# A change to a kernel

A Trainium2 kernel in raw Bass. Each change is traced through the code before it is run; then its result is given, and at the end why.

## The inputs

From the reference program:

~~~python
kernel_name = 'mk_perceiver_d2_seqx_r2_bd2e25'
~~~

The reference program's inputs, by name, type and shape:

~~~text
x: float32 [8, 64, 512]
ctx_768: float32 [8, 1601, 384]
mask_BxS_bf1: bool [8, 64]
mask_BxS2_bf1: bool [8, 1601]
L0_xattn_Wq: float32 [512, 512]
L0_xattn_Wk: float32 [384, 512]
L0_xattn_Wv: float32 [384, 512]
L0_xattn_Wout: float32 [512, 512]
L0_xattn_bout: float32 [512]
L0_attn_Wq: float32 [512, 512]
L0_attn_Wk: float32 [512, 512]
L0_attn_Wv: float32 [512, 512]
L0_ffn_router_weight: float32 [8, 512]
L0_ffn_router_bias: float32 [8]
L0_ffn_gate_up_proj: float32 [8, 512, 1024]
L0_ffn_gate_up_bias: float32 [8, 1024]
L0_ffn_down_proj: float32 [8, 512, 512]
L0_ffn_down_bias: float32 [8, 512]
L1_xattn_Wq: float32 [512, 128]
L1_xattn_Wk: float32 [384, 128]
L1_xattn_Wv: float32 [384, 512]
L1_xattn_W_film_in: float32 [512, 1024]
L1_xattn_b_film_in: float32 [1024]
L1_xattn_W_film_out: float32 [512, 1024]
L1_xattn_b_film_out: float32 [1024]
L1_xattn_g_norm_in: float32 [512]
L1_xattn_b_norm_in: float32 [512]
L1_xattn_g_norm_out: float32 [512]
L1_xattn_b_norm_out: float32 [512]
L1_xattn_g_ffn: float32 [512]
L1_xattn_b_ffn: float32 [512]
L1_xattn_W1: float32 [512, 2048]
L1_xattn_b1: float32 [2048]
L1_xattn_W2: float32 [2048, 512]
L1_xattn_b2: float32 [512]
L1_xattn_log_dt: float32 [512]
L1_xattn_A_re: float32 [512, 64]
L1_xattn_A_im: float32 [512, 64]
L1_xattn_C_re: float32 [512, 64]
L1_xattn_C_im: float32 [512, 64]
L1_xattn_D_skip: float32 [512]
L1_xattn_mod_gate: float32 []
L1_attn_Q: float32 [64, 512, 16]
L1_attn_K: float32 [64, 512, 16]
L1_attn_V: float32 [64, 512, 16]
L1_attn_W: float32 [512, 64, 16]
L1_ffn_W1: float32 [8, 512, 2048]
L1_ffn_b1: float32 [8, 2048]
L1_ffn_W2: float32 [8, 2048, 512]
L1_ffn_b2: float32 [8, 512]
L1_ffn_gate_W: float32 [512, 8]
L1_ffn_shared_W: float32 [512, 512]
L1_ffn_shared_b: float32 [512]
L1_ffn_gamma: float32 [512]
L1_ffn_beta: float32 [512]
~~~

## The kernel

This version passes the check below. Parts that the changes do not touch are left out, as marked.

~~~python
import math
from contextlib import ExitStack
from itertools import accumulate
import numpy as np
import concourse.bass as bass
from concourse import mybir
F32 = mybir.dt.float32
F32R = mybir.dt.float32r
U8 = mybir.dt.uint8
ALU = mybir.AluOpType
ACT = mybir.ActivationFunctionType
AXIS = mybir.AxisListType
P = 128
B, S, D = 8, 64, 512
TOK = B * S
TT = TOK // P
KC = D // P
# ... lines 18 to 23 left out
PAIR = 2
NEG = -1e30
IDLE = 14
EXPERTS = 8
KEPT = 2
TILES = 2 * EXPERTS
PI = math.pi
class Core:
    def __init__(self, nc, ctx):
        self.nc, self.ctx = nc, ctx
# ... lines 34 to 39 stand in the diff
        made = [self.nc.alloc_semaphore(name=f"{stage}_{n}") for n in names.split()]
        ctx.callback(self.left_over.extend, made)
        return made
# ... lines 43 to 50 left out
def bcast(v, parts=P):
    return v.partition_broadcast(parts)
class Norm:
    def __init__(self, core, ctx, name, src, normed, gamma=None, beta=None, side="left"):
        self.core, self.src, self.normed, self.gamma, self.beta = core, src, normed, gamma, beta
        self.stats = core.sb(ctx, f"{name}_stats", [P, TT, 6], side=side)
        self.mv = core.sb(ctx, f"{name}_mv", [P, TT, 2], side=side)
        self.var = core.sb(ctx, f"{name}_var", [P, TT], side=side)
        self.half = core.sb(ctx, f"{name}_half", [P, TT], side=side)
        self.rstd = core.sb(ctx, f"{name}_rstd", [P, TT], side=side)
        self.stats_ready, self.mv_ready, self.rstd_ready, self.normed_ready = core.sems(
            ctx, name, "stats_ready mv_ready rstd_ready normed_ready")
        self.steps = 1 + (gamma is not None) + (beta is not None)
# ... lines 64 to 72 left out
    def inverse_deviation(self, pool):
        G = self.core.nc.gpsimd
        G.memset(self.half[:, :], -0.5).then_inc(self.rstd_ready, 1)
        for n in range(TT // 2):
            part = slice(2 * n, 2 * n + 2)
# ... lines 78 to 82 left out
        V, normed = self.core.nc.vector, self.normed
# ... lines 84 to 97 left out
        V = self.core.nc.vector
# ... lines 99 to 125 left out
def norm_stage(core, name, src, normed, normed_t, ident, gamma=None, beta=None, out=None, ahead=None):
# ... lines 127 to 162 left out
def cross_attention_L0(core, normalise, hold, x, xn, xt, k, ident, w):
    nc = core.nc
    H, DH = 8, 64
    with ExitStack() as ctx:
# ... lines 167 to 205 left out
        R = H // 2
        PARTS = ((0, 0), (1, 0), (0, 1))
# ... lines 208 to 213 left out
        def turned(u, g):
# ... lines 215 to 309 left out
        with ExitStack() as c2:
# ... lines 311 to 321 left out
            with nc.Block() as block:
# ... lines 323 to 496 left out
                def _(act):
                    def exponent(u):
# ... lines 499 to 501 left out
                        nc.scalar.activation(pr[:, 0:GR * 400].rearrange("p (g n) -> p g n", g=GR), s_ps[:, :, 0:400], ACT.Exp,
                                             bias=nmax[:, u % 2:u % 2 + 1])
                        nc.scalar.activation(pr[:, GR * 400:CTX], s_ps[:, GR - 1, 400:401], ACT.Exp,
                                             bias=nmax[:, u % 2:u % 2 + 1]).then_inc(exp_ready, 1)
# ... lines 506 to 546 left out
        with ExitStack() as c2:
# ... lines 548 to 551 left out
            y_ps = core.pb(c2, "x0_y_ps", [P, TT, 512])
            wout_in, bout_in, a_ready, at_ready, y_ready, xb_ready, x_ready = core.sems(
# ... lines 554 to 608 left out
class SelfWeights:
    def __init__(self, core, ctx, w):
        self.w = w
        self.wqk = core.sb(ctx, "s0_wqk", [P, 2, KC, D], side="right")
        self.wv = core.sb(ctx, "s0_wv", [P, KC, D], side="right")
        self.tables = core.sb(ctx, "s0_tables", [P, 2, KC // 2, TOK], side="right")
        self.mask = core.sb(ctx, "s0_mask", [P, P], side="right")
        self.in_q, self.in_k, self.in_v, self.in_tab, self.in_mask = core.sems(ctx, "s0l", "in_q in_k in_v in_tab in_mask")
# ... lines 617 to 624 left out
def self_attention_L0(core, x, xn, ident, weights, norm, sent, back):
    nc = core.nc
    HALF = KC // 2
    PARTS = ((0, 0), (1, 0), (0, 1))
# ... lines 629 to 631 left out
    with ExitStack() as ctx:
# ... lines 633 to 646 left out
        qk_ready, prod_ready, rot_ready, v_ready, v_copied, s_ready, sm_ready, max_ready, exp_ready, inv_ready, p_ready, pt_ready, y_ready = \
# ... lines 648 to 652 left out
        def part(n, p):
            m = ORDER[n % KC]
            return qks[:, p, n // KC, :, m * P:(m + 1) * P]
        with nc.Block() as block:
# ... lines 657 to 713 left out
            def _(dve):
                V = nc.vector
                def weight_low(n):
                    dve.wait_ge(wh_ready, n + 1)
                    V.tensor_tensor(part(n, 1), tile(n), part(n, 0).bitcast(F32), ALU.subtract).then_inc(wl_ready, 1)
# ... lines 719 to 760 left out
            def _(act):
                def weight_high(n):
                    if n % KC == 0:
                        act.wait_ge((in_q, in_k)[n // KC], 16)
                    nc.scalar.copy(part(n, 0), tile(n)).then_inc(wh_ready, 1)
# ... lines 766 to 772 left out
                for c in range(KC):
                    nc.scalar.copy(vs[:, 0, c, :], wv[:, c, :]).then_inc(vh_ready, 1)
                def copy_value(t):
                    act.wait_ge(v_ready, t + 1)
                    nc.scalar.copy(v[:, t, :], ps[:, t, :]).then_inc(v_copied, 1)
# ... lines 778 to 784 left out
                for t in range(TT):
# ... lines 786 to 788 left out
                    nc.scalar.copy(pt[:, t, :], ps[:, KC + t, P:2 * P]).then_inc(pt_ready, 1)
class Mixture:
    def __init__(self, core, ctx, name, route_w, route_b, w):
        E = EXPERTS
        self.route_w, self.route_b, self.w = route_w, route_b, w
        self.wr = core.sb(ctx, f"{name}_wr", [P, KC, E])
        self.br = core.sb(ctx, f"{name}_br", [P, E]) if route_b is not None else None
        self.before = core.sb(ctx, f"{name}_before", [P, P])
        self.numbers = core.sb(ctx, f"{name}_numbers", [P, P])
        self.gate = core.sb(ctx, f"{name}_gate", [P, TT, E])
        self.count = core.sb(ctx, f"{name}_count", [1, E], mybir.dt.int32)
        self.share = core.sb(ctx, f"{name}_share", [P, KEPT, TT])
        self.row = core.sb(ctx, f"{name}_row", [P, KEPT, TT], mybir.dt.uint32)
        self.w_in, self.before_in = core.sems(ctx, f"{name}w", "w_in before_in")
        self.w_loads = 16 if route_b is None else 32
    def load(self, sp):
        sp.dma_start(self.wr[:, :, :], self.route_w.rearrange("(c p) n -> p c n", p=P)).then_inc(self.w_in, 16)
        if self.route_b is not None:
            sp.dma_start(self.br[:, :], bcast(self.route_b)).then_inc(self.w_in, 16)
# ... lines 808 to 825 stand in the diff
    def bias(self, e):
        return self.b2[:, e if self.keep else e % PAIR, :]
    def bias_in(self, e):
        return (self.c_in[0], 16) if self.keep else (self.c_in[e % PAIR], (e // PAIR + 1) * 16)
    def load_up(self, sp, e):
# ... lines 831 to 847 stand in the diff
        sp.dma_start(self.ws[:, :, :], self.w["L1_ffn_shared_W"].rearrange("(c p) n -> p c n", p=P)).then_inc(self.w_in, 16)
        for n, k in enumerate(("L1_ffn_shared_b", "L1_ffn_gamma", "L1_ffn_beta")):
            sp.dma_start(self.rows[:, n, :], bcast(self.w[k])).then_inc(self.w_in, 16)
def experts(core, name, x, xn, xt, acc, chosen, weights, shared, hidden, gated, normalise, sent, back, out, begun=None):
    nc = core.nc
    E = EXPERTS
    ALPHA, LIMIT = 1.702, 7.0
    FILL, TAKEN = -3.0e38, -3.3e38
# ... lines 856 to 862 stand in the diff
    STEPS = 2 * PER + 2
    MORE = P if gated else S
    BLOCKS = P // MORE
    TURNS = (TILES - 1) * BLOCKS
# ... lines 867 to 872 stand in the diff
        pb = core.sb(ctx, f"{name}_pb", [P, TT, E])
        rep = core.sb(ctx, f"{name}_rep", [P, TT, 2 * E])
# ... lines 875 to 885 left out
        place = core.sb(ctx, f"{name}_place", [P, KEPT, TT, E])
        row = core.sb(ctx, f"{name}_row_f", [P, KEPT, TT])
        back_row = core.sb(ctx, f"{name}_back_row", [P, KEPT, TT], mybir.dt.uint32)
# ... lines 889 to 893 left out
        ones = core.sb(ctx, f"{name}_ones", [P, P])
        xr = core.sb(ctx, f"{name}_xr", [P, D])
# ... lines 896 to 902 stand in the diff
        ps = core.pb(ctx, f"{name}_ps", [P, 8, 512])
        tps = ps[:, 0:TT, :].rearrange("p t (c n) -> p t c n", c=KC)
# ... lines 905 to 908 left out
        u_ps = ps[:, 4:6, :].rearrange("p g (n m) -> p g n m", m=P)
        x_ps = ps[:, 6, :].rearrange("p (c n) -> p c n", c=KC)
        y_ps = ps[:, 7, :]
        ur_ps = ht_ps = ps[:, 4:6, :]
        t_ready, xt_ready, l_ready, steps, exp_ready, gate_ready, picked_ready, taken_ready, c_ready, \
            count_ready, padded_ready, n_ready, o_ready, ones_ready, hot_ready, row_ready, rows_sent, most_ready = core.sems(
                ctx, f"{name}r", "t_ready xt_ready l_ready steps exp_ready gate_ready picked_ready taken_ready "
                "c_ready count_ready padded_ready n_ready o_ready ones_ready hot_ready row_ready rows_sent most_ready")
        x_in, x_ready, xg_ready, up_ready, h_ready, down_ready, y_ready, y_out, all_out, w1_free, w2_free, half_taken, bias_added, \
            parts, sig_ready, back_in0, back_in1, back_in2, back_in3, sum_ready = core.sems(
                ctx, name, "x_in x_ready xg_ready up_ready h_ready down_ready y_ready y_out all_out w1_free w2_free half_taken "
                "bias_added parts sig_ready back_in0 back_in1 back_in2 back_in3 sum_ready")
        s_ready, b_ready, g_ready, half_ready, shifted, x_done, x_out = core.sems(
            ctx, f"{name}s", "s_ready b_ready g_ready half_ready shifted x_done x_out")
# ... lines 923 to 931 stand in the diff
            engine.reg_mov(own, 1)
# ... lines 933 to 939 left out
            def one_more(e):
                if e == FINAL:
# ... lines 942 to 962 left out
        with nc.Block() as block:
# ... lines 964 to 992 left out
            def _(pe):
# ... lines 994 to 1052 left out
                if shared:
# ... lines 1054 to 1058 left out
                    last.then_inc(x_ready, 1)
                def down(e, g):
# ... lines 1061 to 1066 stand in the diff
                        for a in range(UPS):
                            for m in range(KC):
                                last = nc.tensor.matmul(u_ps[:, g % 2, a * PER + n, :],
# ... lines 1070 to 1075 left out
                def spread(t, q):
                    pe.wait_ge(y_ready, t)
# ... lines 1078 to 1080 left out
                def gated_turn(e, t, fresh, q=1):
                    first = fresh and e == 0
                    if fresh:
                        pe.wait_ge(w1_in[e % PAIR], (e // PAIR + 1) * 16)
                    pe.wait_ge(xg_ready, t + 1)
                    if not first:
                        pe.wait_ge(h_ready, t * NG - 1)
# ... lines 1088 to 1090 left out
                    if not first:
                        pe.wait_ge(h_ready, t * NG)
                        before = e - 1 if fresh else e
                        down(before, NG - 1).then_inc(down_ready, 1)
                        if fresh:
                            pe.drain().then_inc(w2_free, 1)
                    if fresh:
                        pe.wait_ge(w2_in[e % PAIR], (e // PAIR + 1) * 16)
                    for g in range(1, NG):
                        if not (first and g < 2):
                            pe.wait_ge(h_ready, t * NG + (g - 1))
# ... lines 1102 to 1107 left out
                        if g == 1 and not first:
                            pe.wait_ge(y_ready, t)
                            if e == FINAL and not fresh:
                                spread(t, q - 1)
                        pe.wait_ge(h_ready, t * NG + g)
                        down(e, g - 1)
                def fresh_turn(e, t):
                    pe.wait_ge(w1_in[e % PAIR], (e // PAIR + 1) * 16)
# ... lines 1116 to 1121 left out
                    if e:
                        pe.wait_ge(y_ready, t)
# ... lines 1124 to 1133 stand in the diff
                            pe.wait_ge(x_in, (t + 1) * 16)
                            turn_rows()
                    last.then_inc(down_ready, 1)
                def more_turn(e, t, n, q):
                    pe.wait_ge(xg_ready, t + 1)
                    for p in range(2):
                        for m in range(KC):
                            for half in range(2):
                                lo = half * S
                                last = nc.tensor.matmul(ur_ps[lo:lo + S, p, :], xg[:, m, 0:S],
                                                        w1[:, e % PAIR, m, (2 * p + half) * 512:(2 * p + half + 1) * 512],
                                                        start=(m == 0), stop=(m == KC - 1))
                        last.then_inc(up_ready, NG // 2)
# ... lines 1147 to 1163 stand in the diff
                                                            w2[:, e % PAIR, (2 * p + half) * KC + c, q * (D // 2):(q + 1) * (D // 2)],
                                                            start=(p + c + half == 0), stop=(p == 1 and c == KC - 1 and half == 1))
                    last.then_inc(down_ready, 1)
                if gated:
                    t, q = turns(pe, lambda e, t, row: gated_turn(e, t, True), lambda e, t, n, row, q: gated_turn(e, t, False, q))
                    pe.wait_ge(h_ready, t * NG)
                    down(FINAL, NG - 1).then_inc(down_ready, 1)
# ... lines 1171 to 1174 left out
            def _(dve):
# ... lines 1176 to 1182 left out
                def take_common(t):
                    dve.wait_ge(s_ready, t + 1)
                    V.tensor_tensor(acc[:, t, :], s_ps[:, t, :], shared.rows[:, 0, :], ALU.add).then_inc(b_ready, 1)
# ... lines 1186 to 1290 left out
                def take(t, e):
                    dve.wait_ge(down_ready, t)
                    dve.wait_ge(y_out, t * 16)
                    dve.wait_ge(*weights.bias_in(e))
                    V.tensor_tensor(y[:, :], y_ps, weights.bias(e), ALU.add).then_inc(y_ready, 1)
# ... lines 1296 to 1311 left out
                def add_rows():
                    for r in range(TT):
                        dve.wait_ge(back_in[r], KEPT * 16)
                        for k in range(KEPT):
                            if k:
                                dve.wait_ge(sum_ready, KEPT * r + k)
                            V.scalar_tensor_tensor(acc[:, r, :], yg[:, k, r, :], chosen.share[:, k, r:r + 1], acc[:, r, :],
                                                   ALU.mult, ALU.add).then_inc(sum_ready, 1)
                def gated_turn(e, t, fresh, q=1):
                    if fresh:
                        dve.wait_ge(b1_in[e % PAIR], (e // PAIR + 1) * 16)
                    for g in range(NG):
# ... lines 1324 to 1333 left out
                        dve.wait_ge(parts, done + 2 * PER)
                        V.tensor_scalar(tmp[:, 2, :, :], tmp[:, 1, :, :], -LIMIT, 1.0, ALU.max, ALU.add).then_inc(parts, 1)
                        dve.wait_ge(parts, done + (2 * PER + 1))
# ... lines 1337 to 1339 left out
                        V.tensor_tensor(h[:, g * PER:(g + 1) * PER, :], tmp[:, 2, :, :], tmp[:, 3, :, :],
                                        ALU.mult).then_inc(h_ready, 1)
                        if g == 0 and not (fresh and e == 0):
                            take(t, e - 1 if fresh else e)
                        if g == NG - 1 and e == FINAL:
                            if fresh:
                                first_hot()
                            else:
                                add_final(q - 1)
# ... lines 1349 to 1365 stand in the diff
                        rows, columns = slice(half * S, (half + 1) * S), slice(half * (D // 2), (half + 1) * (D // 2))
                        to = y[0:S, columns] if e == FINAL else y[rows, 0:D // 2]
                        V.tensor_tensor(to, y_ps[rows, 0:D // 2], weights.bias(e)[rows, columns], ALU.add
                                        ).then_inc(half_taken if half == 0 else y_ready, 1)
# ... lines 1370 to 1378 stand in the diff
                    add_rows()
                else:
                    t, q = turns(dve, lambda e, t, row: fresh_turn(e, t), lambda e, t, n, row, q: more_turn(e, t, n, q))
                dve.wait_ge(sum_ready, KEPT * TT)
                add_final(q)
                for r in range(TT):
                    if shared:
# ... lines 1386 to 1390 left out
                        V.scalar_tensor_tensor(xn[:, r, :], acc[:, r, :], last_norm.mv[:, r, 0:1], shared.rows[:, 1, :],
                                               ALU.subtract, ALU.mult).then_inc(shifted, 1)
# ... lines 1393 to 1399 left out
            def _(act):
                for t in range(TT):
                    act.wait_ge(t_ready, t + 1)
                    nc.scalar.copy(xt[:, :, t * P:(t + 1) * P], tps[:, t, :, :]).then_inc(xt_ready, 1)
# ... lines 1404 to 1408 left out
                nc.scalar.copy(chosen.count[0:1, :], g_ps).then_inc(count_ready, 1)
                def load_rows(row):
                    act.dma_start(xr[:, :], sent[bass.ds(row * MORE, P), :]).then_inc(x_in, 16)
                def copy_rows(t, source=x_ps):
                    act.wait_ge(x_ready, t + 1)
                    nc.scalar.copy(xg[:, :, :], source[:, :, :]).then_inc(xg_ready, 1)
# ... lines 1415 to 1417 left out
                def store(t, row):
                    act.wait_ge(y_ready, t)
                    act.dma_start(back[bass.ds(row * MORE, P), :], y[:, :]).then_inc(y_out, 16)
                def gated_turn(e, t, fresh):
# ... lines 1422 to 1425 left out
                    for g in range(NG):
                        if g == NG - 1:
                            copy_rows(t + 1)
                        act.wait_ge(parts, (t * NG + g) * STEPS + PER)
                        nc.scalar.activation(tmp[:, 3, :, :], tmp[:, 0, :, :], ACT.Sigmoid, scale=ALPHA).then_inc(sig_ready, 1)
                        if g == 0 and not first and (fresh or e != FINAL):
# ... lines 1432 to 1448 stand in the diff
                    if e != FINAL:
                        store(t + 1, row)
                def more_turn(e, t, n, row):
# ... lines 1452 to 1459 stand in the diff
                        act.dma_start(back[bass.ds(row * MORE, S), :].rearrange("r (h n) -> h r n", h=2), y[:, 0:D // 2]).then_inc(y_out, 16)
                act.sem_inc(y_out, 16)
                copy_rows(0, first_ps)
                if shared:
                    for t in range(TT):
                        act.wait_ge(b_ready, t + 1)
                        nc.scalar.activation(acc[:, t, :], acc[:, t, :], ACT.Gelu).then_inc(g_ready, 1)
                if gated:
# ... lines 1468 to 1471 left out
            def _(pool):
# ... lines 1473 to 1484 left out
                for r in range(TT):
                    for k in range(KEPT):
# ... lines 1487 to 1489 left out
                if shared:
                    last_norm.inverse_deviation(pool)
def moe_L0(core, x, xn, xt, w, sent, back):
# ... lines 1493 to 1507 stand in the diff
    def __init__(self, core, ctx, w, x, xn):
        self.w = w
        self.xs = core.sb(ctx, "s1_xs", [P, 2, KC, TOK], F32R)
        self.ws = core.sb(ctx, "s1_ws", [P, self.R, 2, KC, P], F32R)
        self.norm = BlockNorm(core, ctx, "n8", x, xn)
        self.norm.place_shift(core, ctx, "n8")
        self.wqk = core.sb(ctx, "s1_wqk", [P, 2, KC, 1024])
        self.in_q, self.in_k = core.sems(ctx, "s1w", "in_q in_k")
# ... lines 1516 to 1521 left out
def self_attention_L1(core, x, ident, w, weights, norm):
    nc = core.nc
    H, DH = 16, 64
    HC = H * DH // P
    G = 4
    NG = H // G
    U = TT * NG
    AHEAD = 3
    R = weights.R
    PARTS = ((0, 0), (1, 0), (0, 1))
    q_scale = math.sqrt(DH / D) ** 2 / DH
    z_scale = math.sqrt(DH / D) * math.sqrt(D / DH) / H
    with ExitStack() as ctx:
# ... lines 1535 to 1547 left out
        in_v, in_m, in_z, wh_ready, wl_ready, vh_ready, vl_ready, p_ready, p_used, s_ready, sm_ready, max_ready, exp_ready, inv_ready, norm_ready, t_ready, \
            pt_ready, y_ready, yh_ready, yl_ready, zh_ready, zl_ready, z_ready, z_used = core.sems(
# ... lines 1550 to 1563 left out
        with nc.Block() as block:
# ... lines 1565 to 1651 left out
            def _(act):
                def weight_high(n):
                    if n % HC == 0:
                        act.wait_ge((in_q, in_k)[n // HC], 16)
                    act.wait_ge(p_ready, n - R + 1)
                    nc.scalar.copy(ws[:, n % R, 0, :, :], tile(n)).then_inc(wh_ready, 1)
# ... lines 1658 to 1712 left out
            def _(dve):
# ... lines 1714 to 1720 left out
                def weight_low(n):
                    dve.wait_ge(wh_ready, n - R + 1)
                    dve.wait_ge(p_ready, n - R + 1)
                    nc.vector.tensor_tensor(ws[:, n % R, 1, :, :], tile(n), ws[:, n % R, 0, :, :].bitcast(F32),
                                            ALU.subtract).then_inc(wl_ready, 1)
# ... lines 1726 to 1751 left out
                def result_low(u):
                    part = slice(2 * (u % NG), 2 * (u % NG) + 2)
# ... lines 1754 to 1756 left out
                def output_low(n):
                    part = slice(2 * n, 2 * n + 2)
# ... lines 1759 to 1794 left out
class FilterTiles:
    N = 64
    STEP = 8
    R = S // STEP
    QUARTER = R // 4
# ... lines 1800 to 1803 left out
    def __init__(self, core, ctx, k, scratch, w):
        self.core, self.k, self.w = core, k, w
        N, R, STEP = self.N, self.R, self.STEP
        self.par = core.sb(ctx, "k_par", [P, 4, KC, N])
        self.dts = core.sb(ctx, "k_dts", [P, KC])
        self.mult = core.sb(ctx, "k_mult", [P, 2 * R])
        self.dta = core.sb(ctx, "k_dta", [P, 2, N])
        self.mag = core.sb(ctx, "k_mag", [P, 2 * R, N])
        self.pw, self.both = (s[:, :, :].rearrange("p t n -> p (t n)").rearrange("p (a m n) -> p a m n", a=2, n=N)
                              for s in scratch)
        self.sm = core.sb(ctx, "k_sm", [P, 8, N])
        self.u = core.sb(ctx, "k_u", [P, 2, R, N])
        self.k_in, self.dt_ready, self.table_ready, self.steps, self.mag_ready, self.angles_ready, self.powers_ready = core.sems(
            ctx, "k", "k_in dt_ready table_ready steps mag_ready angles_ready powers_ready")
        self.done = 0
# ... lines 1819 to 1842 left out
        V = self.core.nc.vector
        shape = [P, 2 * self.R, self.N]
        mult = self.mult[:, :].unsqueeze(2).broadcast_to(shape)
# ... lines 1846 to 1852 left out
        V = self.core.nc.vector
# ... lines 1854 to 1862 left out
        V = self.core.nc.vector
# ... lines 1864 to 1872 left out
        V = self.core.nc.vector
# ... lines 1874 to 1899 left out
        V, sm = self.core.nc.vector, self.sm
# ... lines 1901 to 1907 left out
    def starts(self, dve):
        V, R, STEP = self.core.nc.vector, self.R, self.STEP
# ... lines 1910 to 1921 left out
        shape = [P, self.QUARTER, self.STEP, self.N]
# ... lines 1923 to 1928 left out
        V = self.core.nc.vector
# ... lines 1930 to 1935 left out
    def __init__(self, core, left, right, w):
        self.w = w
        self.turned = core.sb(right, "x1_cxt", [P, PAIR, CC, CTX], side="right")
        self.queries = core.sb(left, "x1_qp", [P, CC, 4, TOK])
        flat = self.turned[:, :, :, :].rearrange("p a c n -> p (a c n)")
        self.wf = flat[:, 0:2 * KC * 2 * D].rearrange("p (a c n) -> p a c n", a=2, c=KC)
        flat = self.queries[:, :, :, :].rearrange("p c h n -> p (c h n)")
        ends = np.cumsum([CC * D, 4 * D, 3 * D, 2 * FREQ, S, D, 1])
        starts = (0, *accumulate((CC * D, 4 * D, 3 * D, 2 * FREQ, S, D, 1)))
        wv, bf, rows, dft, inverse, tm, mg = (flat[:, a:b] for a, b in zip(starts, starts[1:]))
        self.wv = wv.rearrange("p (c n) -> p c n", c=CC)
        self.bf = bf.rearrange("p (a n) -> p a n", a=2)
        self.rows = rows.rearrange("p (a n) -> p a n", a=3)
        self.dft = dft.rearrange("p (a f) -> p a f", a=2)
        self.inverse, self.tm, self.mg = inverse, tm, mg
        self.wf_in, self.few_in = core.sems(left, "mw", "wf_in few_in")
# ... lines 1952 to 1962 left out
        for half in range(2):
# ... lines 1964 to 1980 left out
        after = AttentionWeights(core, hold, w, x, xn)
        feed_forward(core, x, xn, xt, y, ident, forward, after, norm)
    return after
def top_attention(core, normalise, k, xn, xt, c_t, ct, spec_k, mix, ident, w):
    nc = core.nc
    H, DH, TOP = 4, 32, 32
# ... lines 1987 to 2392 left out
    R = 6
    GROUPS = 4
    PARTS = ((0, 0), (1, 0), (0, 1))
# ... lines 2396 to 2503 left out
class Centred:
    def __init__(self, core, ctx, name, src, normed, by_act):
        self.core, self.src, self.normed, self.by_act = core, src, normed, by_act
        self.total = core.sb(ctx, f"{name}_total", [P, TT], side="right")
        self.minus = core.sb(ctx, f"{name}_minus", [P, TT], side="right")
        self.squares = core.sb(ctx, f"{name}_squares", [P, TT], side="right")
        self.junk = core.sb(ctx, f"{name}_junk", [P, D], side="right")
        self.stats = self.junk[:, 0:TT * 6].rearrange("p (t n) -> p t n", n=6)
        self.mv = self.junk[:, TT * 6:TT * 8].rearrange("p (t n) -> p t n", n=2)
        self.var = core.sb(ctx, f"{name}_var", [P, TT], side="right")
        self.half = core.sb(ctx, f"{name}_half", [P, 1], side="right")
        self.rstd = core.sb(ctx, f"{name}_rstd", [P, TT], side="right")
        self.src_ready, self.total_ready, self.minus_ready, self.centred, self.squares_ready, self.half_ready, self.var_ready, self.rstd_ready, \
            self.stats_ready, self.mv_ready, self.normed_ready, self.last_ready = core.sems(
                ctx, name, "src_ready total_ready minus_ready centred squares_ready half_ready var_ready rstd_ready "
                "stats_ready mv_ready normed_ready last_ready")
# ... lines 2520 to 2526 left out
    def act_squares(self, act, t):
        act.wait_ge(self.minus_ready, t + 1)
        self.core.nc.scalar.activation(self.normed[:, t, :], self.src[:, t, :], ACT.Identity,
                                       bias=self.minus[:, t:t + 1]).then_inc(self.centred, 1)
# ... lines 2531 to 2568 left out
def mixing(core, forward, xs, y, spec_k, mix, scale, late, norm):
    nc = core.nc
    with ExitStack() as ctx:
        spec = core.sb(ctx, "mx_spec", [P, 2, 2, 2, D])
        ps = core.pb(ctx, "mx_ps2", [P, 8, 512])
        sp_ready, spec_ready, y_ready, scaled = core.sems(ctx, "mx", "sp_ready spec_ready y_ready scaled")
# ... lines 2575 to 2631 left out
class ForwardWeights:
    def __init__(self, core, ctx, w, turned):
        self.w = w
        self.w1 = core.sb(ctx, "ff_w1", [P, KC, 2048], side="right")
        self.w2 = turned[:, :, :, :].rearrange("p a c n -> p (a c n)")[:, 0:2048 // P * D].rearrange("p (c n) -> p c n", n=D)
        self.b1 = core.sb(ctx, "ff_b1", [P, 2048 // P], side="right")
        bias = core.sb(ctx, "ff_b2", [P, D], side="right")
        spare = turned[:, :, :, :].rearrange("p a c n -> p (a c n)")[:, 2048 // P * D:2048 // P * D + 2 * D].rearrange("p (c n) -> p c n", n=D)
        self.rows = (bias[:, :], spare[:, 0, :], spare[:, 1, :])
        self.columns = core.sb(ctx, "ff_columns", [P, 2, KC], side="right")
        self.w1_in, self.w2_in, self.r_in = core.sems(ctx, "ffw", "w1_in w2_in r_in")
# ... lines 2643 to 2653 left out
def feed_forward(core, x, xn, xt, y, ident, forward, after, norm):
    nc = core.nc
    FC, R = 2048 // P, after.R
    LATE = R
    PARTS = ((0, 0), (1, 0), (0, 1))
    w1, w2, b1, rows, columns = forward.w1, forward.w2, forward.b1, forward.rows, forward.columns
    with ExitStack() as ctx:
        xs, w1s = after.xs, after.ws
        w2s = core.sb(ctx, "ff_w2s", [P, R, 2, D], F32R)
        h = core.sb(ctx, "ff_h", [P, 2, TOK])
        hs = core.sb(ctx, "ff_hs", [P, R, 2, TOK], F32R)
        ps = core.pb(ctx, "ff_ps", [P, 8, 512])
        out = BlockNorm(core, ctx, "n7", y, xn)
        t_ready, xv_ready, xh_ready, xl_ready, w1h_ready, w1l_ready, w2h_ready, w2l_ready, up_ready, g_ready, hh_ready, hl_ready, \
            down_ready, a_ready, b_ready, y_done, shifted, x_done, turn_ready, nh_ready, nl_ready = core.sems(
# ... lines 2669 to 2676 left out
        def turned(t):
            return ps[:, next_bank + t % 2, :].rearrange("p (c n) -> p c n", c=KC)
        with nc.Block() as block:
# ... lines 2680 to 2696 left out
            def _(pe):
# ... lines 2698 to 2708 left out
                def down(n, t):
                    for p, q in PARTS:
                        last = nc.tensor.matmul(ps[:, a_bank + t, :], hs[:, n % R, p, t * P:(t + 1) * P], w2s[:, n % R, q, :],
                                                start=(n == 0 and p + q == 0), stop=(n == FC - 1 and q == 1))
                    return last
# ... lines 2714 to 2789 left out
            def _(dve):
# ... lines 2791 to 2834 left out
                def block_out(t):
# ... lines 2836 to 2840 left out
                    V.scalar_tensor_tensor(xn[:, t, :], y[:, t, :], out.mv[:, t, 0:1], rows[1],
                                           ALU.subtract, ALU.mult).then_inc(shifted, 1)
# ... lines 2843 to 2848 left out
                def next_low(t):
                    dve.wait_ge(nh_ready, t + 1)
                    here = xs[:, :, :, t * P:(t + 1) * P]
                    V.tensor_tensor(here[:, 1, :, :], turned(t), here[:, 0, :, :].bitcast(F32), ALU.subtract).then_inc(nl_ready, 1)
# ... lines 2853 to 2863 left out
def build_program(nc, w, out):
    with ExitStack() as ctx:
# ... lines 2866 to 2871 stand in the diff
        x_in, = core.sems(ctx, "io", "x_in")
        sent = nc.dram_tensor("sent", (TILES * P, D), F32, kind="Internal").ap()
# ... lines 2874 to 2882 left out
        with ExitStack() as hold:
            weights, norm_s0 = cross_attention_L0(core, norm("n0"), hold, x, xn, xt, k, ident, w)
# ... lines 2885 to 2887 left out
        with ExitStack() as hold:
            weights = cross_attention_L1(core, norm("n3"), hold, x, xn, xt, k, ident, w)
# ... lines 2890 to 2894 left out
def laid_out(inputs):
# ... lines 2896 to 2903 left out
    w = {
# ... lines 2905 to 2923 left out
        "L0_ffn_gate_up_bias": a["L0_ffn_gate_up_bias"].reshape(EXPERTS, -1, P).transpose(0, 2, 1),
        "L0_ffn_down_proj": a["L0_ffn_down_proj"],
        "L0_ffn_down_bias": a["L0_ffn_down_bias"],
        "L1_attn_Q": per_head(a["L1_attn_Q"]),
        "L1_attn_K": per_head(a["L1_attn_K"]),
# ... lines 2929 to 2935 stand in the diff
        "numbers": np.tile(np.arange(1, P + 1, dtype=np.float32), (P, 1)),
        "final_wide": np.stack([token + 1, token + 1 + P], axis=1).astype(np.float32),
# ... lines 2938 to 2940 left out
        "L1_xattn_mod_gate": a["L1_xattn_mod_gate"].reshape(1, 1),
        **{k: a[k] for k in ("L1_ffn_W1", "L1_ffn_W2", "L1_ffn_b2", "L1_ffn_gate_W", "L1_ffn_shared_W", "L1_ffn_shared_b",
# ... lines 2943 to 2946 left out
        **{f"L1_xattn_{k}": a[f"L1_xattn_{k}"].reshape(-1, P).T for k in ("b1", "g_ffn", "b_ffn")},
        "L1_xattn_log_dt": a["L1_xattn_log_dt"].reshape(-1, P).T,
# ... lines 2949 to 2961 left out
~~~

## The check

Each version is built for the chip and then run in the instruction-level simulator with its race detector on. The run must end, and the outputs must be finite and agree with the reference within bounds. A version can fail by a data race, a semaphore race, a deadlock, NaN or inf, wrong values, a read of memory that it has not written, or a refusal by the build. The simulator fills memory that was never written with NaN and refuses most reads of bytes that still belong to an earlier tile. The race detector takes semaphore waits and drains, with what follows from them, as order. Queue order serves between TensorE's matmuls and transposes, except in the row-tile case below; on another engine it does not order a compute instruction's write after an earlier compute instruction's read, whatever the distance. It also counts as data races, when nothing orders them, two engines on one PSUM bank and 32-partition quadrant, reads included; two matmuls from different row tiles of one tiling mode into one bank and quadrant; and two Pool instructions in which different Q7 cores both read or both write the same 16 partitions, the cores being counted from each operand's start partition. A wait on an engine's compute instruction covers its earlier compute instructions. Most reads of SBUF or PSUM bytes last written under another tensor's name are refused, padding included.

## Change 1, to the kernel above

~~~diff
--- before.py
+++ after.py
@@ -34,6 +34,8 @@
         self.left_over = []
     def sb(self, ctx, name, shape, dt=F32, side="left"):
         return ctx.enter_context(self.nc.sbuf_tensor(name, list(shape), dt, side=side))
+    def over(self, name, shape, dt, offset):
+        return self.nc.alloc_sbuf_tensor_at(name, list(shape), dt, offset=offset)
     def pb(self, ctx, name, shape, dt=F32):
         return ctx.enter_context(self.nc.psum_tensor(name, list(shape), dt))
     def sems(self, ctx, stage, names):
@@ -808,18 +810,17 @@
         sp.dma_start(self.before[:, :], self.w["before"]).then_inc(self.before_in, 16)
         sp.dma_start(self.numbers[:, :], self.w["numbers"]).then_inc(self.before_in, 16)
 class ExpertWeights:
-    def __init__(self, core, ctx, name, up_w, up_b, down_w, down_b, up_rows=None):
-        self.up_w, self.up_b, self.down_w, self.down_b, self.up_rows = up_w, up_b, down_w, down_b, up_rows
+    def __init__(self, core, ctx, name, up_w, up_b, down_w, down_b, keep):
+        self.up_w, self.up_b, self.down_w, self.down_b = up_w, up_b, down_w, down_b
         self.w1 = core.sb(ctx, f"{name}_w1", [P, PAIR, KC, up_w.shape[2]])
         self.w2 = core.sb(ctx, f"{name}_w2", [P, PAIR, down_w.shape[1] // P, D])
         self.b1 = core.sb(ctx, f"{name}_b1", [P, PAIR, up_b.shape[2]])
-        self.keep = up_rows is None
+        self.keep = keep
         self.b2 = core.sb(ctx, f"{name}_b2", [P, EXPERTS if self.keep else PAIR, D])
-        self.b1_rows = core.sb(ctx, f"{name}_b1_rows", [P, PAIR, 2, 512]) if up_rows is not None else None
-        c_in0, c_in1, w1_in0, w1_in1, w2_in0, w2_in1, b1_in0, b1_in1, rows_in0, rows_in1 = core.sems(
-            ctx, f"{name}w", "c_in0 c_in1 w1_in0 w1_in1 w2_in0 w2_in1 b1_in0 b1_in1 rows_in0 rows_in1")
+        c_in0, c_in1, w1_in0, w1_in1, w2_in0, w2_in1, b1_in0, b1_in1 = core.sems(
+            ctx, f"{name}w", "c_in0 c_in1 w1_in0 w1_in1 w2_in0 w2_in1 b1_in0 b1_in1")
         self.c_in = (c_in0, c_in1)
-        self.w1_in, self.w2_in, self.b1_in, self.rows_in = (w1_in0, w1_in1), (w2_in0, w2_in1), (b1_in0, b1_in1), (rows_in0, rows_in1)
+        self.w1_in, self.w2_in, self.b1_in = (w1_in0, w1_in1), (w2_in0, w2_in1), (b1_in0, b1_in1)
     def load_biases(self, sp):
         if self.keep:
             sp.dma_start(self.b2[:, :, :], bcast(self.down_b)).then_inc(self.c_in[0], 16)
@@ -831,17 +832,15 @@
         sp.dma_start(self.w1[:, e % PAIR, :, :], self.up_w[e].rearrange("(c p) n -> p c n", p=P)).then_inc(self.w1_in[e % PAIR], 16)
     def load_down(self, sp, e):
         sp.dma_start(self.b1[:, e % PAIR, :], self.up_b[e]).then_inc(self.b1_in[e % PAIR], 16)
-        if self.b1_rows is not None:
-            for half in range(2):
-                sp.dma_start(self.b1_rows[half * S:(half + 1) * S, e % PAIR, :, :], bcast(self.up_rows[e, half], S)
-                             ).then_inc(self.rows_in[e % PAIR], 16)
         if not self.keep:
             sp.dma_start(self.b2[:, e % PAIR, :], bcast(self.down_b[e])).then_inc(self.c_in[e % PAIR], 16)
         sp.dma_start(self.w2[:, e % PAIR, :, :], self.down_w[e].rearrange("(c p) n -> p c n", p=P)).then_inc(self.w2_in[e % PAIR], 16)
 class Shared:
     def __init__(self, core, ctx, w):
         self.w = w
+        self.ws_at = core.nc.sbuf_base
         self.ws = core.sb(ctx, "m1_ws", [P, KC, D])
+        self.rows_at = core.nc.sbuf_base
         self.rows = core.sb(ctx, "m1_rows", [P, 3, D])
         self.w_in, = core.sems(ctx, "m1s", "w_in")
     def load(self, sp):
@@ -856,7 +855,7 @@
     ROUND = 1.5 * 2 ** 23
     HC = hidden // P
     w1, w2, b1 = weights.w1, weights.w2, weights.b1
-    w1_in, w2_in, b1_in, rows_in = weights.w1_in, weights.w2_in, weights.b1_in, weights.rows_in
+    w1_in, w2_in, b1_in = weights.w1_in, weights.w2_in, weights.b1_in
     UPS = w1.shape[3] // hidden
     PER = 4 // UPS
     NG = HC // PER
@@ -867,6 +866,8 @@
     SENT = KEPT * TT * 16
     FINAL = E - 1
     ZERO = TILES * P
+    PARTS = ((0, 0), (1, 0), (0, 1))
+    SLOTS = 4
     final_rows = nc.dram_tensor(f"{name}_final", (P, 2 * TT), F32, kind="Internal").ap()
     with ExitStack() as ctx:
         sc = core.sb(ctx, f"{name}_sc", [P, TT, 2 * E])
@@ -896,7 +897,12 @@
         xg = core.sb(ctx, f"{name}_xg", [P, KC, P])
         y = core.sb(ctx, f"{name}_y", [P, D])
         tmp = core.sb(ctx, f"{name}_tmp", [P, 4, PER, P]) if gated else None
-        hr = None if gated else core.sb(ctx, f"{name}_hr", [P, 2, 512])
+        if not gated:
+            w2s_at = nc.sbuf_base
+            w2s = core.sb(ctx, f"{name}_w2s", [P, 2 * SLOTS - 1, D], F32R)
+            w2s_end = core.over(f"{name}_w2s_end", [P, D], F32R, shared.rows_at)
+            hr = core.over(f"{name}_hr", [P, 2, 512], F32, w2s_at)
+            hs = (core.over(f"{name}_hs0", [P, HC, P], F32R, shared.ws_at), core.over(f"{name}_hs1", [P, HC, P], F32R, core.xt_at))
         h = xt[:, :, :].rearrange("p c n -> p (c n)").rearrange("p (c n) -> p c n", n=P)
         norm = begun or Norm(core, ctx, f"{name}_n", x, xn)
         last_norm = Norm(core, ctx, f"{name}_l", acc, acc) if shared else None
@@ -923,9 +929,14 @@
         added, smooth, turned = core.sems(ctx, f"{name}m", "added smooth turned")
         final_made, final_out, final_in, wanted_in, wanted_ready, final_hot, final_sum0, final_sum1, final_sum2, final_sum3 = core.sems(
             ctx, f"{name}f", "final_made final_out final_in wanted_in wanted_ready final_hot final_sum0 final_sum1 final_sum2 final_sum3")
+        if not gated:
+            hh_ready, hl_ready, w2h_ready, w2l_ready, w2_used = core.sems(ctx, f"{name}d", "hh_ready hl_ready w2h_ready w2l_ready w2_used")
         final_sum = (final_sum0, final_sum1, final_sum2, final_sum3)
         back_in = (back_in0, back_in1, back_in2, back_in3)
         yg = w1[:, 0, :, :].rearrange("p c n -> p (c n)")[:, 0:KEPT * TT * D].rearrange("p (k t n) -> p k t n", k=KEPT, t=TT)
+        def down_part(c, part):
+            n = 2 * (c % SLOTS) + part
+            return w2s[:, n, :] if n < 2 * SLOTS - 1 else w2s_end[:, :]
         def turns(engine, fresh, more):
             register, further, rows, own = (engine.alloc_register(f"{name}_{n}_{engine.engine.name}")
                                             for n in ("turns", "further", "rows", "own"))
@@ -1061,6 +1072,16 @@
                     for c in range(g * PER, (g + 1) * PER):
                         last = nc.tensor.matmul(y_ps, h[:, c, :], w2[:, e % PAIR, c, :], start=(c == 0), stop=(c == HC - 1))
                     return last
+                def down_parts(e, t, g):
+                    pe.wait_ge(hl_ready, e * NG + (g + 1))
+                    for c in range(g * PER, (g + 1) * PER):
+                        pe.wait_ge(w2l_ready, e * HC + (c + 1))
+                        for p, q in PARTS:
+                            last = nc.tensor.matmul(y_ps, hs[p][:, c, :], down_part(c, q),
+                                                    start=(c == 0 and p + q == 0), stop=(c == HC - 1 and q == 1))
+                        if c < HC - 1:
+                            last.then_inc(w2_used, 1)
+                    return last
                 def up(e, t, g):
                     for n in range(PER):
                         c = g * PER + n
@@ -1124,10 +1145,8 @@
                     one = up(e, t, 1)
                     if e:
                         one.then_inc(w2_free, 1)
-                    pe.wait_ge(w2_in[e % PAIR], (e // PAIR + 1) * 16)
                     for g in range(NG):
-                        pe.wait_ge(h_ready, t * NG + (g + 1))
-                        last = down(e, g)
+                        last = down_parts(e, t, g)
                         if g + 2 < NG:
                             up(e, t, g + 2)
                         if g + 3 == NG:
@@ -1147,17 +1166,17 @@
                     if e == FINAL:
                         spread(t, q - 1)
                     for p in range(2):
-                        pe.wait_ge(smooth, n * 2 + (p + 1))
+                        pe.wait_ge(added, n * 2 + (p + 1))
                         for c in range(KC):
                             last = nc.tensor.transpose(ht_ps[:, p, c * P:(c + 1) * P], hr[:, p, c * P:(c + 1) * P], core.ident[:, :])
                         last.then_inc(turned, 1)
-                        if p == 0:
+                    pe.wait_ge(y_ready, t)
+                    for p in range(2):
+                        if p == 1:
                             pe.wait_ge(x_in, (t + 1) * 16)
                             turn_rows()
-                    pe.wait_ge(y_ready, t)
-                    for p in range(2):
-                        pe.wait_ge(h_ready, t * NG + (p + 1) * (NG // 2))
                         for c in range(KC):
+                            pe.wait_ge(smooth, n * 2 * KC + (p * KC + c + 1))
                             for half in range(2):
                                 for q in range(2):
                                     last = nc.tensor.matmul(y_ps[q * S:(q + 1) * S, 0:D // 2], h[:, p * KC + c, half * S:(half + 1) * S],
@@ -1349,17 +1368,13 @@
                                 dve.sem_inc(y_out, 16)
                                 next_hot(q)
                 def more_turn(e, t, n, q):
-                    dve.wait_ge(rows_in[e % PAIR], (e // PAIR + 1) * 32)
                     for p in range(2):
                         dve.wait_ge(up_ready, t * NG + (p + 1) * (NG // 2))
-                        V.tensor_tensor(hr[:, p, :], ur_ps[:, p, :], weights.b1_rows[:, e % PAIR, p, :], ALU.add).then_inc(added, 1)
+                        V.tensor_copy(hr[:, p, :], ur_ps[:, p, :]).then_inc(added, 1)
                     if e == FINAL:
                         add_final(q - 1)
                         dve.sem_inc(y_out, 16)
                         next_hot(q)
-                    for p in range(2):
-                        dve.wait_ge(turned, n * 2 + (p + 1))
-                        V.tensor_copy(h[:, p * KC:(p + 1) * KC, :], ht_ps[:, p, :].rearrange("p (c n) -> p c n", n=P)).then_inc(h_ready, NG // 2)
                     dve.wait_ge(down_ready, t + 1)
                     dve.wait_ge(y_out, (t + 1) * 16)
                     for half in range(2):
@@ -1370,9 +1385,25 @@
                 def fresh_turn(e, t):
                     if e == FINAL:
                         first_hot()
+                    for g in range(NG):
+                        part = slice(g * PER, (g + 1) * PER)
+                        if g == 0:
+                            for c in range(PER):
+                                weight_low(e, c)
+                        dve.wait_ge(hh_ready, e * NG + (g + 1))
+                        V.tensor_tensor(hs[1][:, part, :], u_ps[:, g % 2, :, :], hs[0][:, part, :].bitcast(F32),
+                                        ALU.subtract).then_inc(hl_ready, 1)
+                        if g + 1 < NG:
+                            for c in range((g + 1) * PER, (g + 2) * PER):
+                                weight_low(e, c)
+                    take(t + 1, e)
+                    if e == FINAL:
                         dve.wait_ge(half_ready, 2 * TT)
                         add_rows()
-                    take(t + 1, e)
+                def weight_low(e, c):
+                    dve.wait_ge(w2h_ready, e * HC + (c + 1))
+                    V.tensor_tensor(down_part(c, 1), w2[:, e % PAIR, c, :], down_part(c, 0).bitcast(F32),
+                                    ALU.subtract).then_inc(w2l_ready, 1)
                 if gated:
                     t, q = turns(dve, lambda e, t, row: gated_turn(e, t, True), lambda e, t, n, row, q: gated_turn(e, t, False, q))
                     take(t, FINAL)
@@ -1432,17 +1463,32 @@
                             store(t, t - 1)
                         if g == NG - 1 and fresh and e == FINAL:
                             rows_back(t)
+                def weight_high(e, c):
+                    if c >= SLOTS:
+                        act.wait_ge(w2_used, e * (HC - 1) + (c - SLOTS + 1))
+                    nc.scalar.copy(down_part(c, 0), w2[:, e % PAIR, c, :]).then_inc(w2h_ready, 1)
                 def fresh_turn(e, t, row):
                     if e:
                         act.wait_ge(x_ready, t + 1)
                         load_rows(row + BLOCKS)
                     act.wait_ge(b1_in[e % PAIR], (e // PAIR + 1) * 16)
+                    act.wait_ge(w2_in[e % PAIR], (e // PAIR + 1) * 16)
+                    if e:
+                        act.wait_ge(down_ready, t)
+                    for c in range(PER):
+                        weight_high(e, c)
                     for g in range(NG):
+                        part = slice(g * PER, (g + 1) * PER)
                         act.wait_ge(up_ready, t * NG + (g + 1))
                         for n in range(PER):
                             c = g * PER + n
-                            last = nc.scalar.activation(h[:, c, :], u_ps[:, g % 2, n, :], ACT.Gelu, bias=b1[:, e % PAIR, c:c + 1])
+                            last = nc.scalar.activation(u_ps[:, g % 2, n, :], u_ps[:, g % 2, n, :], ACT.Gelu, bias=b1[:, e % PAIR, c:c + 1])
                         last.then_inc(h_ready, 1)
+                        act.wait_ge(h_ready, e * NG + (g + 1))
+                        nc.scalar.copy(hs[0][:, part, :], u_ps[:, g % 2, :, :]).then_inc(hh_ready, 1)
+                        if g + 1 < NG:
+                            for c in range((g + 1) * PER, (g + 2) * PER):
+                                weight_high(e, c)
                         if g == 1 and e == FINAL:
                             rows_back(t)
                     copy_rows(t + 1)
@@ -1452,8 +1498,13 @@
                     act.wait_ge(x_ready, t + 1)
                     load_rows(row + 1)
                     for p in range(2):
-                        act.wait_ge(added, n * 2 + (p + 1))
-                        nc.scalar.activation(hr[:, p, :], hr[:, p, :], ACT.Gelu).then_inc(smooth, 1)
+                        act.wait_ge(turned, n * 2 + (p + 1))
+                        for c in range(KC):
+                            for half in range(2):
+                                chunk = (2 * p + half) * KC + c
+                                last = nc.scalar.activation(h[:, p * KC + c, half * S:(half + 1) * S], ht_ps[:, p, c * P + half * S:c * P + (half + 1) * S],
+                                                            ACT.Gelu, bias=b1[:, e % PAIR, chunk:chunk + 1])
+                            last.then_inc(smooth, 1)
                     copy_rows(t + 1)
                     if e != FINAL:
                         act.wait_ge(y_ready, t + 1)
@@ -1493,15 +1544,14 @@
     with ExitStack() as ctx:
         chosen = Mixture(core, ctx, "m0", w["L0_ffn_router_weight"], w["L0_ffn_router_bias"], w)
         weights = ExpertWeights(core, ctx, "e0", w["L0_ffn_gate_up_proj"], w["L0_ffn_gate_up_bias"],
-                                w["L0_ffn_down_proj"], w["L0_ffn_down_bias"])
+                                w["L0_ffn_down_proj"], w["L0_ffn_down_bias"], True)
         experts(core, "e0", x, xn, xt, x, chosen, weights, None, 512, True, False, sent, back, None)
 def moe_L1(core, x, xn, xt, w, norm, sent, back, out):
     with ExitStack() as ctx:
         chosen = Mixture(core, ctx, "m1", w["L1_ffn_gate_W"], None, w)
         acc = core.sb(ctx, "m1_acc", [P, TT, D])
         shared = Shared(core, ctx, w)
-        weights = ExpertWeights(core, ctx, "e1", w["L1_ffn_W1"], w["L1_ffn_b1"], w["L1_ffn_W2"], w["L1_ffn_b2"],
-                                w["L1_ffn_b1_rows"])
+        weights = ExpertWeights(core, ctx, "e1", w["L1_ffn_W1"], w["L1_ffn_b1"], w["L1_ffn_W2"], w["L1_ffn_b2"], False)
         experts(core, "e1", x, xn, xt, acc, chosen, weights, shared, 2048, False, True, sent, back, out, norm)
 class AttentionWeights:
     R = 4
@@ -2866,6 +2916,7 @@
         core = Core(nc, ctx)
         x = core.sb(ctx, "x", [P, TT, D])
         xn = core.sb(ctx, "xn", [P, TT, D])
+        core.xt_at = nc.sbuf_base
         xt = core.sb(ctx, "xt", [P, KC, TOK])
         k = core.sb(ctx, "k", [P, KC, S])
         ident = core.ident = core.sb(ctx, "ident", [P, P])
@@ -2929,7 +2980,6 @@
         "L1_attn_V": per_head(a["L1_attn_V"]),
         "L1_attn_W": a["L1_attn_W"].transpose(2, 1, 0).reshape(-1, D),
         "L1_ffn_b1": a["L1_ffn_b1"].reshape(EXPERTS, -1, P).transpose(0, 2, 1),
-        "L1_ffn_b1_rows": a["L1_ffn_b1"].reshape(EXPERTS, 2, 2, 512).transpose(0, 2, 1, 3),
         "mask_x": a["mask_BxS_bf1"].reshape(1, TOK).view(np.uint8),
         "mask_ctx": a["mask_BxS2_bf1"].view(np.uint8),
         "before": (token[:, None] < token[None, :]).astype(np.float32),
~~~

### Trace

1. Hunks in order.
- `Core.over`: places a new named SBUF tensor at a given offset.
- `ExpertWeights`: drops `b1_rows`, `rows_in` and their DMA; `keep` becomes an argument (True for e0, False for e1, as before).
- `Shared`: records `ws_at`, `rows_at`.
- `experts`: adds `PARTS`, `SLOTS = 4`; `w2s` [P, 7, 512] F32R; `w2s_end` over `rows`; `hr` over `w2s`; `hs0` over `ws`; `hs1` over `xt`; semaphores `hh_ready hl_ready w2h_ready w2l_ready w2_used`; `down_part`.
- PE: `down_parts` replaces `down` in `fresh_turn`, and the `w2_in` and `h_ready` waits go; `more_turn` waits on `added` and on `smooth` per chunk.
- DVE: `more_turn` copies without bias and loses the copy to `h` with its `h_ready` increments; `fresh_turn` gains `weight_low` and the `hs[1]` subtract.
- ACT: `weight_high`, Gelu in place in `u_ps`, copy to `hs[0]`; `more_turn` does Gelu from `ht_ps` into `h`.
- `xt_at` recorded; `L1_ffn_b1_rows` dropped.

2. Constants for e1. `hidden` = 2048, HC = 16. `more_turn` reads `w1` columns up to 4·512 = 2048, so UPS = 1, PER = 4, NG = 4. `hs0` is 16·128·4 = 8 KiB, equal to `ws` (4·512·4). `hs1` is 8 KiB, equal to `xt`. `w2s_end` is 2 KiB, covering `rows[:, 0, :]` only. `hr` is 4 KiB, covering `w2s` n = 0, 1. Space: +14 KiB, −4 KiB (`hr`), −8 KiB (`b1_rows`), a net 2 KiB; the total cannot be formed. The e0 call is gated and enters none of the new code.

3. Operands. Gelu writes fp32 into PSUM, a 4-byte dtype. The `hs[1]` subtract has one PSUM input, `u_ps`. F32R outputs on ACT and DVE, with F32R matmul operands, have the same form as `w2s`/`hs` in `feed_forward`; each matmul is 128×128 by 128×512 into bank 7, one bank. No illegal operand appears in the printed lines.

4. Names over shared bytes. Is any read made under a stale name? `ws` and `rows[:, 0, :]` are read in the shared stage. ACT runs `act.wait_ge(b_ready, t + 1)` for t = 0..3 before its turns, and `b_ready` follows `s_ready`, so both reads precede ACT's `hs[0]` write. DVE's write to `w2s_end` (c = 3, part 1, n = 7) waits `w2h_ready` ≥ 4, which follows that ACT wait. `rows[:, 1, :]` lies beyond 2 KiB and keeps its name. `h` (view of `xt`) in `more_turn` is written by ACT for chunks 0..7, both halves, before PE reads it under `smooth`. `hr` is rewritten by DVE before the transposes. These close.

5. Weight ring, e = 0. `weight_high` c = 0..3 fills n = 0, 2, 4, 6; c = 4 waits `w2_used` ≥ 0·15 + 1; c = 15 waits ≥ 12. PE increments for c = 0..14, 15 per expert, matching `e * (HC - 1)`. For e = 1, c = 0..3 are covered by `act.wait_ge(down_ready, t)`. `weight_low` waits `w2h_ready` ≥ 16e + c + 1, and PE waits `w2l_ready` likewise. Cycle check at g = 0: ACT gives `hh_ready` 1, DVE gives `hl_ready` 1, PE runs c = 0 and raises `w2_used`, ACT proceeds to c = 4. No cycle arises.

6. `h_ready` count. Only ACT's `fresh_turn` now increments it, 4 per expert, so `e * NG + (g + 1)` is right for the new self-wait. Does an old wait on `h_ready` at `t * NG` survive? Lines 1116 to 1121 of PE's `fresh_turn` are left out; no finding is drawn from them.

7. `u_ps` banks 4 and 5 within a fresh turn. `up(e, t, g + 2)` follows `down_parts(g)`, which waited `hl_ready` ≥ 4e + g + 1; that follows DVE's read, and through `hh_ready` ACT's Gelu and copy. DVE reads bank g % 2 after `hh_ready`, while ACT's next work is on the other bank. Ordered.

8. `hr` over `w2s` n = 0, 1. DVE's `hr` write in `more_turn` waits `up_ready`, raised by PE matmuls after the fresh turn's `down_parts`; the Trainium skill, PSUM — Partial Sum Buffer, states matmuls complete in program order, so the wait covers those reads. In the other direction ACT's `down_ready` ≥ t covers the previous turn's transposes of `hr`, and DVE follows through `w2h_ready`. Closed.

9. Banks 4 and 5 at the start of `more_turn`. PE waits `xg_ready` ≥ t + 1 and writes `ur_ps`. In a fresh turn ACT's `copy_rows(t + 1)` comes after all Gelus, and DVE's last read precedes `down_parts(3)` through `hl_ready`. After a previous `more_turn`, ACT's reads of `ht_ps` precede `copy_rows(t + 1)`, and PE also waited every `smooth`. Ordered. The transposes wait `added`, after DVE's read of the same bank.

10. ACT reading `ht_ps` in `more_turn`. p = 0 reads bank 4 after `turned` ≥ 2n + 1, while PE transposes into bank 5 and DVE's copy for p = 1 reads bank 5: different banks. `smooth` goes up 8 per turn and PE waits 8n + 1..8n + 8. Bias chunk (2p + half)·4 + c matches the `w2` index.

11. ACT writing `h` in `more_turn` over `hs1` bytes. After a fresh turn, `turned` follows PE's `down_parts` reads of `hs1`, and `hl_ready` puts DVE's writes before. After an earlier `more_turn`, `turned` follows PE's reads of `h`. Closed.

12. DVE writing `hs[1]` and ACT writing `hs[0]` at a new expert. ACT waited `down_ready` ≥ t, covering PE's reads of `hs` and `h`; DVE follows through `hh_ready`. At e = 0 the earlier `xt` reads by PE precede `up_ready`; other readers of `xt` are in lines left out.

13. Release of `w2` and `b1`. `w2_free` rides on `up(e, t, 1)` of the next expert. ACT's and DVE's reads of `w2[e-1]` precede `w2l_ready` waits that PE passed. ACT's new `b1` reads in `more_turn` precede the `smooth` waits, the last at 8n + 8. PE's `w2` reads in `more_turn`, now without its own `w2_in` wait, follow ACT's `w2_in` wait through `w2l_ready`. DVE's `b2` read precedes `pe.wait_ge(y_ready, t)`. Closed.

14. `turn_rows` moved to p = 1. It writes bank 6, outside the bank 7 accumulation, so the bits stay. ACT issues `load_rows` first, so `x_in` arrives without a cycle.

15. `add_rows` moved after `take(t + 1, e)` at e = 7. `yg` lies in `w1` slot 0, expert 7 uses slot 1. `rows_back` at g = 1 is unchanged in place, and DVE's subtracts no longer stand behind `add_rows`, which avoids a cycle.

16. Values. High plus low parts with three products, start at c = 0 (0,0), stop at c = 15 (0,1), keep near-fp32 accuracy.

17. Weighing. No printed line gives a fault. The riskiest access is ACT's write of `w2s` n = 0 over `hr`, closed by `act.wait_ge(down_ready, t)`. The remaining risks lie in unprinted waits, alignment of the recorded `sbuf_base` offsets, and space. The forecast is a pass.

Verdict before the run: it passes the check (chance of passing: 66 in 100).

### Result

The version failed with a data race.

~~~text
RaceCondition: Single-core race (core 0)
READ(m1_acc) without proper synchronization with prior op WRITE(m1_acc) which is DVE instruction #1583, but this READ is only synchronized with DVE instructions through #1582.
Prior Instruction I-19617 : DVE TensorScalarPtr wait:S[e1_sum_ready]>=7 out=[dt.float32@m1_acc_set+1536:[[2048, 128], [1, 512]]] in=[dt.float32@e1_w1_set+3584:[[16384, 128], [1, 512]], dt.float32@m1_share_set+7:[[8, 128], [1, 1]], dt.float32@m1_acc_set+1536:[[2048, 128], [1, 512]]] op0=AluOpType.mult reverse0=False op1=AluOpType.add reverse1=False apply_transpose=False is_tensor_scalar_addr=False is_scalar_tensor_tensor=True is_tensor_tensor_scan=False negate_second_output=False  update:S[e1_sum_ready]++1
Current Instruction I-19708 : DVE TensorTensor wait:S[e1f_final_sum3]>=R[DVE_tmp_19699] out=[dt.float32@m1_acc_set+1536:[[2048, 128], [1, 512]]] in=[dt.float32@m1_acc_set+1536:[[2048, 128], [1, 512]], dt.float32@e1_ps_set+1536:[[4096, 128], [1, 512]]] op=AluOpType.add  update:S[e1_bias_added]++1
~~~

## Trying a fix

The message says that DVE's `add_final` adds to `acc[:, 3, :]` while ordered only through DVE #1582; the write #1583 is the last of `add_rows` (r = 3, k = 1, waiting `sum_ready` ≥ 7). That wait covers the first seven writes; nothing waits for the eighth before `more_turn` runs `add_final(q - 1)`. Formerly `take(t + 1, e)` followed `add_rows`, so its `y_ready` increment covered all eight. PE's `spread` waits `y_ready`, and likely raises the `final_sum3` that `add_final` awaits. The change moved `take` ahead of `add_rows`, so the chain misses #1583. A repair must wait for `sum_ready` = KEPT * TT = 8 after `add_rows`. Waiting there keeps the new order; the gated path and the tail already reach the same wait.

~~~diff
--- before.py
+++ after.py
@@ -1401,4 +1401,5 @@
                         dve.wait_ge(half_ready, 2 * TT)
                         add_rows()
+                        dve.wait_ge(sum_ready, KEPT * TT)
                 def weight_low(e, c):
                     dve.wait_ge(w2h_ready, e * HC + (c + 1))
~~~

`add_rows` raises `sum_ready` 4·2 = 8 times and the new wait asks for exactly 8, so it needs only DVE's own completed instructions and can close no cycle. Every later `add_final` then follows all writes of `acc`. No space or count changes. The run had already reached the last expert's further turn, so the earlier turns held; what remains is that turn's end, the final norm in left-out lines, and the values. Chance of passing: 86 in 100.

The patched version passed the check.

The run confirms that the missing wait was the fault; the patched version was not run on a chip. The patch cures it with real order. It also holds the two `hr` copies of expert 7's first further turn, which need no `acc`. Moving `take(t + 1, e)` back behind `add_rows()` would be another repair, not run, at the cost of the new order, so "must" in the try is too strict. The new wait puts every later `add_final` behind the writes of `add_rows`; it does not order one `add_final` behind the writes that an earlier `add_final` makes to `acc`, so "all writes of `acc`" says too much. That `spread` raises `final_sum3` was a guess at left-out lines.

## Why change 1 failed

The check decides it: semaphore waits and drains, with what follows from them, order a DVE read after an earlier DVE write.

The Trainium skill, VectorE: DVE Perf Modes, calls a same-engine read-after-write unsafe between consecutive ops, but one intervening DVE op removed the fault in measurement. Two `hr` copies intervene here, so likely only the checker objects (chip: not run). The page adds that AWS's compiler also treats such a read as needing a semaphore.

The trace in hindsight. Step 15 saw the move, "`add_rows` moved after `take(t + 1, e)` at e = 7", but tested only the `yg` slot, the place of `rows_back` and a possible cycle. Step 1's list of the DVE hunks had left the move out. Step 15 did not ask who next reads `acc`, or what `y_ready` from `take` used to cover.

Three printed places showed the gap:
- `add_rows` has no wait after its last increment; its highest wait is 7 of 8.
- `spread` opens with `pe.wait_ge(y_ready, t)`, the increment that now precedes `add_rows`.
- The closing `add_final(q)` is guarded by `dve.wait_ge(sum_ready, KEPT * TT)`, while in the failing version nothing of the kind stood between `add_rows` and `add_final(q - 1)`.

No step visited the reads of `acc` after `add_rows`. Step 17's "No printed line gives a fault" is false, and it named the wrong riskiest access. Step 15's "no longer stand behind" is also loose, since the subtracts are new. The counts in steps 2, 5 and 10 recount correctly.

To carry over. When a change swaps two blocks on one engine, list what the semaphore increment of the formerly later block covered, and check that each later access that conflicts with the other block's reads or writes still has a wait chain from them. On engines other than TensorE this holds within the same engine too.
